# A change to a kernel

A Trainium2 kernel in raw Bass. Each change is traced through the code before it is run; then its result is given, and at the end why.

## The inputs

From the reference program:

~~~python
kernel_name = 'mk_macaron_d1_jaxref_r4_ecbefa'
_drawn_inputs = setup_inputs
def setup_inputs(seed: int=0):
    np.random.seed(seed)
    _w = jnp.asarray
    def _L0_attn_setup():
        import jax, jax.numpy as jnp
        import numpy as np
        EPS = 1.1920929e-07
        def _rms(x):
            return x * jax.lax.rsqrt(jnp.mean(x * x, axis=-1, keepdims=True) + EPS)
        key = jax.random.key(seed)
        k0, k1, k2, k3 = jax.random.split(key, 4)
        B, S, D, DFF = (4, 512, 512, 2048)
        x = jax.random.normal(k0, (B, S, D), dtype=jnp.float32)
        w_qkv = jax.random.normal(k1, (3 * D, D), dtype=jnp.float32) * 0.02
        w_swiglu = jax.random.normal(k2, (2 * DFF, D), dtype=jnp.float32) * 0.02
        w_out = jax.random.normal(k3, (D, DFF), dtype=jnp.float32) * 0.02
        return {'x': x, 'w_qkv': w_qkv, 'w_swiglu': w_swiglu, 'w_out': w_out}
    _L0_attn_in = _L0_attn_setup()
    def _L0_ffn_setup():
        import jax, jax.numpy as jnp
        import numpy as np
        K = 2
        SCALING = 16.0 / 16.0
        key = jax.random.key(seed)
        ks = jax.random.split(key, 7)
        B, T, D, O, E, R = (2, 1024, 512, 512, 8, 16)
        return {'x': jax.random.normal(ks[0], (B, T, D), dtype=jnp.float32), 'W': jax.random.normal(ks[1], (O, D), dtype=jnp.float32) * (1.0 / np.sqrt(D)), 'b': jax.random.normal(ks[2], (O,), dtype=jnp.float32) * 0.02, 'lora_A': jax.random.normal(ks[3], (E, R, D), dtype=jnp.float32) * (1.0 / np.sqrt(D)), 'lora_B': jax.random.normal(ks[4], (E, O, R), dtype=jnp.float32) * 0.02, 'gate_w': jax.random.normal(ks[5], (E, D), dtype=jnp.float32) * 0.02, 'gate_b': jax.random.normal(ks[6], (E,), dtype=jnp.float32) * 0.02}
    _L0_ffn_in = _L0_ffn_setup()
    _d = {'L0_attn_x': _L0_attn_in['x'], 'L0_attn_w_qkv': _L0_attn_in['w_qkv'], 'L0_attn_w_swiglu': _L0_attn_in['w_swiglu'], 'L0_attn_w_out': _L0_attn_in['w_out'], 'L0_ffn_W': _L0_ffn_in['W'], 'L0_ffn_b': _L0_ffn_in['b'], 'L0_ffn_lora_A': _L0_ffn_in['lora_A'], 'L0_ffn_lora_B': _L0_ffn_in['lora_B'], 'L0_ffn_gate_w': _L0_ffn_in['gate_w'], 'L0_ffn_gate_b': _L0_ffn_in['gate_b']}
    _x0 = _d['L0_attn_x']
    _d['L0_attn_x'] = jax.random.normal(jax.random.fold_in(jax.random.key(seed), 1), (4, 1024, 512), dtype=_x0.dtype)
    del _x0
    return _d
def setup_inputs(seed=0):
    import zlib
    import numpy as np
    out = dict(_drawn_inputs(seed))
    spreads = {}
    factors = {'L0_attn_w_qkv': 8.0,
     'L0_attn_w_swiglu': 8.0,
     'L0_attn_w_out': 8.0,
     'L0_ffn_b': 4.645,
     'L0_ffn_gate_b': 23.551}
    for name, (base, spread) in spreads.items():
        noise = np.random.default_rng([zlib.crc32(name.encode()), seed]).standard_normal(out[name].shape)
        drawn = base * np.exp(spread * noise) if base else spread * noise
        out[name] = jnp.asarray(drawn.astype(out[name].dtype))
    for name, factor in factors.items():
        out[name] = (out[name] * factor).astype(out[name].dtype)
    return out
~~~

## The kernel

This version passes the check below.

~~~python
from contextlib import ExitStack
import numpy as np
import concourse.bass as bass
from concourse import mybir
from concourse.alu_op_type import AluOpType as ALU
F32 = mybir.dt.float32
F32R = mybir.dt.float32r
U32 = mybir.dt.uint32
ACT = mybir.ActivationFunctionType
P = 128
D = 512
KT = D // P
E, R = 8, 16
ER = E * R
AG = ER + E
DFF = 2048
NF = DFF // P
TOKENS = 4096
SEQ = 1024
CHUNK = 512
TPC = CHUNK // P
NCH = TOKENS // CHUNK
CPS = SEQ // CHUNK
LN_EPS = 1e-5
RMS_EPS = 1.1920929e-07
SUM_EPS = 1e-6
O_AG = 0
O_B = O_AG + KT * AG
O_W = O_B + D
O_K = O_W + KT * D
O_V = O_K + KT * D
O_Q = O_V + KT * D
RES = O_Q + KT * D
PIECES = 8
PIECE = RES // PIECES
assert PIECE * PIECES == RES and PIECES % 2 == 0
REC = 2 * D + D
PART = 512
STEPS = (
    "gate act_gate T1 out_a LN3a hi0 hi1 hi2 lo0 lo1 lo2 up act_up AG1 low out_b SK LN3b",
    "gate act_gate TG1 out_a T3 hi0 hi1 hi2 lo0 lo1 lo2 up act_up low WB1 out_b LN2b AG3",
    "gate act_gate T2 out_a hi0 hi1 hi2 lo0 lo1 lo2 up act_up low TG3 K V out_b Q LN1a",
    "gate act_gate TW out_a TWV hi0 hi1 hi2 lo0 up act_up TE lo1 lo2 low out_b LN1b RA RB Y WB3 DN3",
)
FIRST_STEP = "out_a T1 out_b hi0 hi1 hi2 lo0 lo1 gate act_gate AG1 up act_up lo2 low LN3a SK LN3b"
STAGE1 = ("SK", "LN1a", "LN1b", "T1", "AG1", "TG1", "WB1", "LN2b", "T2", "K", "V", "Q", "TW", "TWV", "TE",
          "RA", "RB", "Y")
TAIL = range(3, 3 + TPC)
STAGE3 = {piece.format(k): (piece.format(""), k)
          for k in TAIL for piece in ("LN{}a", "LN{}b", "T{}", "AG{}", "TG{}", "WB{}", "DN{}")}
TAIL_STEPS = ("out_a LN3a out_b LN3b LN4a T3 LN4b LN5a T4 LN5b LN6a AG3 T5 LN6b TG3 T6 AG4 AG5 WB3 TG4 "
              "AG6 DN3 WB4 TG5 WB5 DN4 TG6 WB6 DN5 DN6")
def chunk_items(with1, with3, first=False):
    for f in range(NF):
        for name in (STEPS[f % TPC] if f else FIRST_STEP).split():
            if name in STAGE1 and not with1 and not (name == "SK" and f == 0):
                continue
            if name in STAGE3 and not with3 or first and f == 0 and name in ("out_a", "out_b"):
                continue
            yield name, f, f // TPC
def build_program(nc, x, resident, stream, half_bias, gate_bias, consts, out):
    with ExitStack() as ctx:
        def sb(name, shape, dt=F32):
            return ctx.enter_context(nc.sbuf_tensor(name, shape, dt))
        def bank(name):
            return ctx.enter_context(nc.psum_tensor(name, [P, 512], F32))
        def sem(name):
            return ctx.enter_context(nc.semaphore(name))
        res_hi, res_lo = sb("res_hi", [P, RES], F32R), sb("res_lo", [P, RES], F32R)
        raw = [sb(f"raw{i}", [P, REC]) for i in range(2)]
        rec_hi = [sb(f"rec_hi{i}", [P, REC], F32R) for i in range(2)]
        rec_lo = [sb(f"rec_lo{i}", [P, REC], F32R) for i in range(2)]
        bias_raw = sb("bias_raw", [P, D])
        gbias = sb("gbias", [P, E])
        const = sb("const", [P, 2 * P + E])
        ident, ones, iota = const[:, 0:P], const[:, P:2 * P], const[:, 2 * P:2 * P + E]
        minus_half = sb("minus_half", [P, 2])
        x0 = [sb(f"x0_{i}", [P, D]) for i in range(2)]
        x1 = sb("x1", [P, D])
        skip = [[sb(f"skip{p}_{t}", [P, D]) for t in range(TPC)] for p in range(2)]
        y_hi = [sb(f"y_hi{p}", [P, KT, CHUNK], F32R) for p in range(2)]
        y_lo = [sb(f"y_lo{p}", [P, KT, CHUNK], F32R) for p in range(2)]
        w_tok, wv_tok, eq_tok = sb("w_tok", [P, D]), sb("wv_tok", [P, D]), sb("eq_tok", [P, D])
        cum_w, cum_wv, yf = sb("cum_w", [P, D]), sb("cum_wv", [P, D]), sb("yf", [P, D])
        carry_w, carry_wv = sb("carry_w", [P, KT]), sb("carry_wv", [P, KT])
        hid = sb("hid", [P, CHUNK])
        h_hi = [sb(f"h_hi{i}", [P, CHUNK], F32R) for i in range(2)]
        h_lo = [sb(f"h_lo{i}", [P, CHUNK], F32R) for i in range(2)]
        norm = {k: sb(f"norm{k}", [P, D]) for k in (1, 2, 3)}
        xt_hi = {k: sb(f"xt_hi{k}", [P, D], F32R) for k in (1, 2, 3)}
        xt_lo = {k: sb(f"xt_lo{k}", [P, D], F32R) for k in (1, 2, 3)}
        bn6 = {k: sb(f"bn6_{k}", [P, 6]) for k in (1, 2, *TAIL)}
        mv = {k: sb(f"mv{k}", [P, 2]) for k in (1, 2, *TAIL)}
        ve = {k: sb(f"ve{k}", [P, 2]) for k in (1, 2, *TAIL)}
        rs = {k: sb(f"rs{k}", [P, 2]) for k in (1, 2, *TAIL)}
        skip_ab = sb("skip_ab", [P, 2])
        lg = {k: sb(f"lg{k}", [P, E]) for k in (1, *TAIL)}
        top = {k: sb(f"top{k}", [P, 8]) for k in (1, *TAIL)}
        idx = {k: sb(f"idx{k}", [P, 8], U32) for k in (1, *TAIL)}
        idxf = {k: sb(f"idxf{k}", [P, 2]) for k in (1, *TAIL)}
        ex = {k: sb(f"ex{k}", [P, 1]) for k in (1, *TAIL)}
        gden = {k: sb(f"gden{k}", [P, 1]) for k in (1, *TAIL)}
        grec = {k: sb(f"grec{k}", [P, 1]) for k in (1, *TAIL)}
        second = {k: sb(f"second{k}", [P, E]) for k in (1, *TAIL)}
        gt = {k: sb(f"gt{k}", [P, E]) for k in (1, *TAIL)}
        gated = {k: sb(f"gated{k}", [P, ER]) for k in (1, 3)}
        gt_hi = {k: sb(f"gt_hi{k}", [P, P], F32R) for k in (1, 3)}
        gt_lo = {k: sb(f"gt_lo{k}", [P, P], F32R) for k in (1, 3)}
        for k, rows, at in ((4, norm[1], 0), (5, norm[2], 1), (6, w_tok, 2)):
            norm[k] = rows
            xt_hi[k], xt_lo[k] = y_hi[0][:, at, :], y_lo[0][:, at, :]
            gated[k] = (wv_tok, eq_tok, yf)[at][:, 0:ER]
            gt_hi[k], gt_lo[k] = y_hi[0][:, 3, at * P:(at + 1) * P], y_lo[0][:, 3, at * P:(at + 1) * P]
        qk_sum = {k: sb(f"{k}_sum", [P, 1]) for k in "kq"}
        qk_ms = {k: sb(f"{k}_ms", [P, 1]) for k in "kq"}
        qk_r = {k: sb(f"{k}_r", [P, 1]) for k in "kq"}
        q_neg = sb("q_neg", [P, 1])
        bank_g, bank_u = bank("bank_g"), bank("bank_u")
        bank_o = [bank(f"bank_o{t}") for t in range(TPC)]
        bank_x = [bank("bank_x0"), bank("bank_x1")]
        x0_, x1_ = bank_x
        BANK = {"T1": x0_, "AG1": x0_, "TG1": x0_, "WB1": x0_, "T2": x0_, "K": x0_, "V": x1_, "Q": x0_,
                "TW": x1_, "TWV": x0_, "TE": x1_}
        for name, (_, k) in STAGE3.items():
            BANK[name] = (x1_, x0_, bank_g, bank_u)[k - 3]
        EARLY = dict(BANK, T1=bank_o[0], AG1=bank_o[1], TG1=bank_o[2], WB1=bank_o[3], T2=bank_g, K=bank_u,
                     TW=bank_g, TWV=bank_u)
        def side_bank(name, f):
            return (EARLY if f < 0 else BANK)[name]
        S = {}
        for name in (
            "const_loaded", "bias_ready", "const_ready", "res_hi_ready", "res_lo_ready",
            "rec_hi_ready", "rec_lo_ready",
            *(f"{event}{k}" for k in (1, 2, *TAIL) for event in ("stats", "rstd", "norm", "xt_hi", "xt_lo")),
            *(f"t{k}_done" for k in (1, 2, *TAIL)),
            *(f"{event}{k}" for k in (1, *TAIL) for event in ("top", "ex", "gated", "gt_hi", "gt_lo")),
            *(f"{piece}{k}_done" for k in (1, *TAIL) for piece in ("ag", "tg", "wb")),
            "resid1", "resid3", "skip_ab_ready", "skip_ready", "x1_ready", "x3_ready",
            "k_done", "k_sum", "k_scale", "w_ready", "v_done", "wv_ready", "q_done", "q_sum", "q_scale",
            "eq_ready", "tw_done", "twv_done", "te_done", "cumw_ready", "cumwv_ready", "den_ready",
            "yf_ready", "yhi_ready", "ylo_ready",
            "g_done", "u_done", "tanh_ready", "gate_used", "h_ready", "hhi_ready", "hlo_ready", "out_done",
            "x2_ready",
            *(f"ln{k}_order" for k in (1, 2, *TAIL)), *(f"gate{k}_order" for k in (1, *TAIL)),
            "sum_order", "y_order",
            *(f"pool{k}_order" for k in (1, 2, *TAIL)), "poolk_order", "poolq_order",
        ):
            S[name] = sem(name)
        raw_loaded = [sem("raw0_loaded"), sem("raw1_loaded")]
        x_loaded = [sem("x0_loaded"), sem("x1_loaded")]
        out_stored = [sem(f"out_stored{t}") for t in range(TPC)]
        def after(eng, name, count):
            if not (isinstance(count, int) and count <= 0):
                eng.wait_ge(S[name], count)
        def apart(eng):
            eng.nop(nofuse=True)
        class Order:
            def __init__(self, eng, name, per, n):
                self.eng, self.sem, self.per, self.n, self.done = eng, S[name], per, n, 0
            def __call__(self, ins):
                ins.then_inc(self.sem, 1)
                self.done += 1
                assert self.done <= self.per
                self.eng.wait_ge(self.sem, self.n * self.per + self.done)
            def end(self):
                assert self.done == self.per, (self.done, self.per)
        def f32(ap):
            return ap.bitcast(F32)
        def sp_load_record(sp, f, ring):
            sp.dma_start(raw[ring][:, :], stream[f % NF]).then_inc(raw_loaded[ring], 16)
        def sp_item(sp, name, f, t, c, par):
            j, m = c + 1, 4 * (c - 1) + t
            last = isinstance(c, int) and c == NCH - 1
            if name == "gate" and not (last and f == NF - 1):
                after(sp, "rec_hi_ready", 3 * (NF * c + f + 1))
                after(sp, "rec_lo_ready", 3 * (NF * c + f + 1))
                sp_load_record(sp, f + 2, f % 2)
            elif name == "T1" and not (f < 0 and t == 0):
                sp_load_x(sp, 4 * j + t, t)
            elif name in STAGE3 and STAGE3[name][0] == "DN":
                after(sp, "x3_ready", m + 1)
                sp.dma_start(out[bass.ds(m * P, P), :], skip[1 - par][t][:, :]).then_inc(out_stored[t], 16)
        def sp_load_x(sp, n, t):
            after(sp, "x1_ready", n)
            sp.dma_start(x0[(t + 1) % 2][:, :], x[bass.ds((n + 1) * P, P), :]).then_inc(x_loaded[(t + 1) % 2], 16)
        def mm3(pe, acc, st_hi, st_lo, mv_hi, mv_lo, start, stop):
            pe.matmul(acc, st_hi, mv_hi, start=start, stop=False)
            pe.matmul(acc, st_hi, mv_lo, start=False, stop=False)
            return pe.matmul(acc, st_lo, mv_hi, start=False, stop=stop)
        def pe_transpose4(pe, b, src):
            for kt in range(KT):
                last = pe.transpose(b[:, kt * P:(kt + 1) * P], src[:, kt * P:(kt + 1) * P], ident)
            return last
        def pe_from_x(pe, k, acc, o, width, stop=True):
            for kt in range(KT):
                a, b = o + kt * width, o + (kt + 1) * width
                cols = slice(kt * P, (kt + 1) * P)
                last = mm3(pe, acc, xt_hi[k][:, cols], xt_lo[k][:, cols], res_hi[:, a:b], res_lo[:, a:b],
                           kt == 0, stop and kt == KT - 1)
            return last
        def res_need(end):
            return -(-end // PIECE)
        def pe_item(pe, name, f, t, c, par):
            n, m, F = 4 * (c + 1) + t, 4 * (c - 1) + t, NF * c + f
            ring = f % 2
            if name == "gate":
                if f == 0:
                    after(pe, "ylo_ready", 4 * (c + 1))
                after(pe, "rec_lo_ready", 3 * F + 1)
                after(pe, "gate_used", F)
                for kt in range(KT):
                    cols = slice(kt * P, (kt + 1) * P)
                    last = mm3(pe, bank_g[:, :], rec_hi[ring][:, cols], rec_lo[ring][:, cols],
                               y_hi[par][:, kt, :], y_lo[par][:, kt, :], kt == 0, kt == KT - 1)
                last.then_inc(S["g_done"], 1)
            elif name == "up":
                after(pe, "rec_lo_ready", 3 * F + 2)
                after(pe, "h_ready", F)
                for kt in range(KT):
                    cols = slice(D + kt * P, D + (kt + 1) * P)
                    last = mm3(pe, bank_u[:, :], rec_hi[ring][:, cols], rec_lo[ring][:, cols],
                               y_hi[par][:, kt, :], y_lo[par][:, kt, :], kt == 0, kt == KT - 1)
                last.then_inc(S["u_done"], 1)
            elif name in ("out_a", "out_b"):
                if name == "out_a":
                    after(pe, "rec_lo_ready", 3 * F + 3)
                    after(pe, "hlo_ready", F)
                    if f == 1:
                        after(pe, "x2_ready", 4 * c)
                for t2 in ((0, 1) if name == "out_a" else (2, 3)):
                    cols = slice(t2 * P, (t2 + 1) * P)
                    last = mm3(pe, bank_o[t2][:, :], h_hi[1 - ring][:, cols], h_lo[1 - ring][:, cols],
                               rec_hi[ring][:, 2 * D:REC], rec_lo[ring][:, 2 * D:REC], f == 1, f == 0)
                last.then_inc(S["out_done"], 1)
            elif name in STAGE1:
                pe_stage1(pe, name, n, m, f)
            elif name in STAGE3:
                pe_stage3(pe, *STAGE3[name], n, m)
        def pe_stage1(pe, name, n, m, f):
            if name not in BANK:
                return
            b = side_bank(name, f)
            if name == "T1":
                if f >= 0:
                    after(pe, "cumwv_ready", n)
                after(pe, "norm1", n + 1)
                pe_transpose4(pe, b, norm[1]).then_inc(S["t1_done"], 1)
            elif name == "AG1":
                pe.wait_ge(S["res_lo_ready"], res_need(O_B))
                after(pe, "xt_lo1", n + 1)
                pe_from_x(pe, 1, b[:, 0:AG], O_AG, AG).then_inc(S["ag1_done"], 1)
            elif name == "TG1":
                after(pe, "gated1", n + 1)
                pe.transpose(b[:, 0:P], gated[1][:, :], ident).then_inc(S["tg1_done"], 1)
            elif name == "WB1":
                pe.wait_ge(S["res_lo_ready"], res_need(O_K))
                after(pe, "gt_lo1", n + 1)
                pe_from_x(pe, 1, b[:, :], O_W, D, stop=False)
                mm3(pe, b[:, :], gt_hi[1][:, :], gt_lo[1][:, :], res_hi[:, O_B:O_W], res_lo[:, O_B:O_W],
                    False, True).then_inc(S["wb1_done"], 1)
            elif name == "T2":
                after(pe, "norm2", n + 1)
                pe_transpose4(pe, b, norm[2]).then_inc(S["t2_done"], 1)
            elif name == "K":
                pe.wait_ge(S["res_lo_ready"], res_need(O_V))
                after(pe, "xt_lo2", n + 1)
                after(pe, "cumwv_ready", n)
                pe_from_x(pe, 2, b[:, :], O_K, D).then_inc(S["k_done"], 1)
            elif name == "V":
                pe.wait_ge(S["res_lo_ready"], res_need(O_Q))
                after(pe, "den_ready", n)
                if not (isinstance(m, int) and m < 0):
                    after(pe, "gt_lo3", m + 1)
                pe_from_x(pe, 2, b[:, :], O_V, D).then_inc(S["v_done"], 1)
            elif name == "Q":
                pe.wait_ge(S["res_lo_ready"], PIECES)
                after(pe, "w_ready", n + 1)
                pe_from_x(pe, 2, b[:, :], O_Q, D).then_inc(S["q_done"], 1)
            elif name == "TW":
                after(pe, "wv_ready", n + 1)
                pe_transpose4(pe, b, w_tok).then_inc(S["tw_done"], 1)
            elif name == "TWV":
                if f >= 0:
                    after(pe, "eq_ready", n + 1)
                pe_transpose4(pe, b, wv_tok).then_inc(S["twv_done"], 1)
            elif name == "TE":
                after(pe, "cumw_ready", n + 1)
                if f < 0:
                    after(pe, "eq_ready", n + 1)
                pe_transpose4(pe, b, eq_tok).then_inc(S["te_done"], 1)
        def set_count(k, m):
            return m if k == 3 else 0
        def pe_stage3(pe, piece, k, n, m):
            if piece in ("LNa", "LNb"):
                return
            b, i = BANK[f"T{k}"], set_count(k, m)
            if piece == "T":
                if k == 3:
                    after(pe, "den_ready", min(n, TPC * NCH) if isinstance(n, int) else n)
                    after(pe, "x3_ready", m)
                after(pe, f"norm{k}", i + 1)
                pe_transpose4(pe, b, norm[k]).then_inc(S[f"t{k}_done"], 1)
            elif piece == "AG":
                after(pe, f"xt_lo{k}", i + 1)
                pe_from_x(pe, k, b[:, 0:AG], O_AG, AG).then_inc(S[f"ag{k}_done"], 1)
            elif piece == "TG":
                after(pe, f"gated{k}", i + 1)
                pe.transpose(b[:, 0:P], gated[k][:, :], ident).then_inc(S[f"tg{k}_done"], 1)
            elif piece == "WB":
                if not (isinstance(n, int) and n >= TPC * NCH):
                    after(pe, "den_ready", n + 1)
                after(pe, f"gt_lo{k}", i + 1)
                pe_from_x(pe, k, b[:, :], O_W, D, stop=False)
                mm3(pe, b[:, :], gt_hi[k][:, :], gt_lo[k][:, :], res_hi[:, O_B:O_W], res_lo[:, O_B:O_W],
                    False, True).then_inc(S[f"wb{k}_done"], 1)
        def act_item(act, name, f, t, c, par):
            n, m, F = 4 * (c + 1) + t, 4 * (c - 1) + t, NF * c + f
            ring = f % 2
            if name == "gate":
                after(act, "g_done", F + 1)
                after(act, "hlo_ready", F)
                act.activation(hid[:, :], bank_g[:, :], ACT.Tanh, scale=0.5).then_inc(S["tanh_ready"], 1)
            elif name == "act_up":
                after(act, "h_ready", F + 1)
                after(act, "out_done", 2 * (F - 1))
                act.activation(h_hi[ring][:, :], hid[:, :], ACT.Copy).then_inc(S["hhi_ready"], 1)
            elif name in ("hi0", "hi1", "hi2"):
                split_hi(act, int(name[-1]), 1 - ring, f + 1, F + 1, c)
            elif name in STAGE1:
                act_stage1(act, name, n, t, c, 1 - par, f)
            elif name in STAGE3:
                k = STAGE3[name][1]
                act_ffn(act, name, k, set_count(k, m), f)
            elif name.startswith("res"):
                i = int(name[3:])
                cols = slice(i * PIECE, (i + 1) * PIECE)
                act.wait_ge(raw_loaded[i % 2], 16 * (i // 2 + 1))
                act.activation(res_hi[:, cols], raw[i % 2][:, 0:PIECE], ACT.Copy).then_inc(S["res_hi_ready"], 1)
        def split_wait_ring(eng, part, F):
            if part == 0:
                after(eng, "g_done", F - 1)
            elif part == 1:
                after(eng, "u_done", F - 1)
            else:
                after(eng, "out_done", 2 * (F - 2))
        def raw_count(f, c):
            return 16 * (PIECES // 2 + NF // 2 * c + f // 2 + 1)
        def split_hi(act, part, ring, f, F, c):
            cols = slice(part * PART, (part + 1) * PART)
            if part == 0:
                act.wait_ge(raw_loaded[ring], raw_count(f, c))
            split_wait_ring(act, part, F)
            act.activation(rec_hi[ring][:, cols], raw[ring][:, cols], ACT.Copy).then_inc(S["rec_hi_ready"], 1)
        def act_ffn(act, name, k, n, f):
            if name == f"T{k}":
                after(act, f"t{k}_done", n + 1)
                after(act, f"wb{k}_done", n)
                act.activation(xt_hi[k][:, :], side_bank(name, f)[:, :], ACT.Copy).then_inc(S[f"xt_hi{k}"], 1)
            elif name == f"AG{k}":
                after(act, f"top{k}", n + 1)
                act.activation(ex[k][:, :], top[k][:, 0:1], ACT.Exp, bias=top[k][:, 1:2],
                               scale=-1.0).then_inc(S[f"ex{k}"], 1)
            elif name == f"TG{k}":
                after(act, f"tg{k}_done", n + 1)
                act.activation(gt_hi[k][:, :], side_bank(name, f)[:, 0:P], ACT.Copy).then_inc(S[f"gt_hi{k}"], 1)
        def act_stage1(act, name, n, t, c, par, f):
            act_ffn(act, name, 1, n, f)
            if name == "T2":
                after(act, "t2_done", n + 1)
                after(act, "q_done", n)
                act.activation(xt_hi[2][:, :], side_bank(name, f)[:, :], ACT.Copy).then_inc(S["xt_hi2"], 1)
            elif name in ("K", "Q"):
                k = name.lower()
                dst, gone, ready, sign = ((w_tok, "tw_done", "w_ready", 1) if k == "k" else
                                          (eq_tok, "te_done", "eq_ready", -1))
                after(act, f"{k}_done", n + 1)
                after(act, gone, n)
                act.activation(dst[:, :], side_bank(name, f)[:, :], ACT.Square,
                               accum_out=qk_sum[k][:, :]).then_inc(S[f"{k}_sum"], 1)
                after(act, f"{k}_scale", n + 1)
                act.activation(dst[:, :], side_bank(name, f)[:, :], ACT.Exp,
                               scale=(qk_r["k"] if sign > 0 else q_neg)[:, 0:1]).then_inc(S[ready], 1)
            elif name == "Y":
                after(act, "yf_ready", n + 1)
                after(act, "u_done", NF * c)
                act.activation(y_hi[par][:, :, t * P:(t + 1) * P], yf[:, :].rearrange("p (k m) -> p k m", k=KT),
                               ACT.Copy).then_inc(S["yhi_ready"], 1)
        def dve_item(dve, name, f, t, c, par):
            n, m, F = 4 * (c + 1) + t, 4 * (c - 1) + t, NF * c + f
            ring = f % 2
            if name == "act_gate":
                after(dve, "tanh_ready", F + 1)
                o = Order(dve, "gate_used", 1, F)
                o(dve.scalar_tensor_tensor(out=hid[:, :], in0=hid[:, :], scalar=1.0, in1=bank_g[:, :],
                                           op0=ALU.add, op1=ALU.mult))
                o.end()
            elif name == "act_up":
                after(dve, "u_done", F + 1)
                dve.tensor_tensor(hid[:, :], hid[:, :], bank_u[:, :], ALU.mult).then_inc(S["h_ready"], 1)
            elif name == "low":
                after(dve, "hhi_ready", F + 1)
                dve.tensor_tensor(h_lo[ring][:, :], hid[:, :], f32(h_hi[ring][:, :]),
                                  ALU.subtract).then_inc(S["hlo_ready"], 1)
            elif name in ("out_a", "out_b"):
                if f == 0:
                    after(dve, "out_done", 2 * F - (1 if name == "out_a" else 0))
                    after(dve, "skip_ready", NF // 4 * c)
                    for t2 in ((0, 1) if name == "out_a" else (2, 3)):
                        sk = skip[1 - par][t2]
                        dve.scalar_tensor_tensor(out=sk[:, :], in0=bank_o[t2][:, :], scalar=0.5, in1=sk[:, :],
                                                 op0=ALU.mult, op1=ALU.add).then_inc(S["x2_ready"], 1)
            elif name in ("lo0", "lo1", "lo2"):
                split_lo(dve, int(name[-1]), 1 - ring, F + 1)
            elif name in STAGE1:
                dve_stage1(dve, name, n, t, c, 1 - par, f)
            elif name in STAGE3:
                dve_stage3(dve, name, *STAGE3[name], m, t, 1 - par, f)
            elif name.startswith("res"):
                i = int(name[3:])
                cols = slice(i * PIECE, (i + 1) * PIECE)
                after(dve, "res_hi_ready", i + 1)
                dve.tensor_tensor(res_lo[:, cols], raw[i % 2][:, 0:PIECE], f32(res_hi[:, cols]),
                                  ALU.subtract).then_inc(S["res_lo_ready"], 1)
        def split_lo(dve, part, ring, F):
            cols = slice(part * PART, (part + 1) * PART)
            after(dve, "rec_hi_ready", 3 * F + part + 1)
            split_wait_ring(dve, part, F)
            dve.tensor_tensor(rec_lo[ring][:, cols], raw[ring][:, cols], f32(rec_hi[ring][:, cols]),
                              ALU.subtract).then_inc(S["rec_lo_ready"], 1)
        def dve_ffn(dve, name, k, n, f):
            if name == f"T{k}":
                after(dve, f"xt_hi{k}", n + 1)
                dve.tensor_tensor(xt_lo[k][:, :], side_bank(name, f)[:, :], f32(xt_hi[k][:, :]),
                                  ALU.subtract).then_inc(S[f"xt_lo{k}"], 1)
            elif name == f"AG{k}":
                dve_gating(dve, k, n, side_bank(name, f))
            elif name == f"TG{k}":
                after(dve, f"gt_hi{k}", n + 1)
                dve.tensor_tensor(gt_lo[k][:, :], side_bank(name, f)[:, 0:P], f32(gt_hi[k][:, :]),
                                  ALU.subtract).then_inc(S[f"gt_lo{k}"], 1)
        def dve_gating(dve, k, n, b):
            order, base = S[f"gate{k}_order"], 7 * n
            after(dve, f"ag{k}_done", n + 1)
            dve.tensor_tensor(lg[k][:, :], b[:, ER:AG], gbias[:, :], ALU.add).then_inc(order, 1)
            dve.wait_ge(order, base + 1)
            apart(dve)
            dve.max(top[k][:, :], lg[k][:, :]).then_inc(S[f"top{k}"], 1)
            after(dve, f"top{k}", n + 1)
            apart(dve)
            dve.max_index(idx[k][:, :], top[k][:, :], lg[k][:, :]).then_inc(order, 1)
            dve.wait_ge(order, base + 2)
            dve.tensor_copy(idxf[k][:, :], idx[k][:, 0:2]).then_inc(order, 1)
            after(dve, f"ex{k}", n + 1)
            dve.tensor_scalar(gden[k][:, :], ex[k][:, :], 1.0, None, ALU.add).then_inc(order, 1)
            dve.wait_ge(order, base + 3)
            dve.tensor_scalar(second[k][:, :], iota, idxf[k][:, 1:2], ex[k][:, :],
                              ALU.is_equal, ALU.mult).then_inc(order, 1)
            dve.wait_ge(order, base + 4)
            dve.reciprocal(grec[k][:, :], gden[k][:, :]).then_inc(order, 1)
            dve.wait_ge(order, base + 5)
            dve.scalar_tensor_tensor(out=gt[k][:, :], in0=iota, scalar=idxf[k][:, 0:1], in1=second[k][:, :],
                                     op0=ALU.is_equal, op1=ALU.add).then_inc(order, 1)
            dve.wait_ge(order, base + 7)
            after(dve, f"tg{k}_done", n)
            dve.scalar_tensor_tensor(out=gated[k][:, :].rearrange("p (e r) -> p e r", e=E),
                                     in0=b[:, 0:ER].rearrange("p (e r) -> p e r", e=E), scalar=grec[k][:, 0:1],
                                     in1=gt[k][:, :].unsqueeze(2).to_broadcast([P, E, R]),
                                     op0=ALU.mult, op1=ALU.mult).then_inc(S[f"gated{k}"], 1)
        def dve_stats(dve, k, n, src):
            o = Order(dve, f"ln{k}_order", 1, n)
            o(dve.bn_stats(bn6[k][:, :], src))
            apart(dve)
            dve.bn_aggr(mv[k][:, :], bn6[k][:, :]).then_inc(S[f"stats{k}"], 1)
        def dve_norm(dve, k, n, src):
            after(dve, f"rstd{k}", n + 1)
            after(dve, f"t{k}_done", n)
            col = 1 if k == 2 else 0
            dve.tensor_scalar(norm[k][:, :], src, mv[k][:, 0:1], rs[k][:, col:col + 1],
                              ALU.subtract, ALU.mult).then_inc(S[f"norm{k}"], 1)
        def XCOUNT(n, t):
            return 8 * (n - t % 2) + 16
        def dve_stage1(dve, name, n, t, c, par, f):
            j = c + 1
            x_next = x0[(t + 1) % 2][:, :]
            dve_ffn(dve, name, 1, n, f)
            if name == "LN1a":
                dve.wait_ge(x_loaded[(t + 1) % 2], XCOUNT(n + 1, t + 1))
                dve_stats(dve, 1, n + 1, x_next)
            elif name == "LN1b":
                dve_norm(dve, 1, n + 1, x_next)
            if name == "WB1":
                after(dve, "wb1_done", n + 1)
                after(dve, "resid1", n + 1)
                dve.scalar_tensor_tensor(out=x1[:, :], in0=side_bank(name, f)[:, :], scalar=0.5, in1=x0[t % 2][:, :],
                                         op0=ALU.mult, op1=ALU.add).then_inc(S["x1_ready"], 1)
                after(dve, "x1_ready", n + 1)
                dve_stats(dve, 2, n, x1[:, :])
            elif name == "LN2b":
                dve_norm(dve, 2, n, x1[:, :])
            elif name == "SK":
                chunk, par_s, t_s = (j, par, t - 1) if t else (c, 1 - par, TPC - 1)
                if not (isinstance(chunk, int) and chunk < 2):
                    dve.wait_ge(out_stored[t_s], 16 * (chunk - 1))
                after(dve, "skip_ab_ready", n)
                apart(dve)
                dve.tensor_scalar(skip[par_s][t_s][:, :], x1[:, :], skip_ab[:, 0:1], skip_ab[:, 1:2],
                                  ALU.mult, ALU.subtract).then_inc(S["skip_ready"], 1)
            elif name == "T2":
                after(dve, "xt_hi2", n + 1)
                dve.tensor_tensor(xt_lo[2][:, :], side_bank(name, f)[:, :], f32(xt_hi[2][:, :]),
                                  ALU.subtract).then_inc(S["xt_lo2"], 1)
            elif name == "V":
                after(dve, "v_done", n + 1)
                after(dve, "w_ready", n + 1)
                after(dve, "twv_done", n)
                dve.tensor_tensor(wv_tok[:, :], w_tok[:, :], side_bank(name, f)[:, :], ALU.mult).then_inc(S["wv_ready"], 1)
            elif name == "TW":
                after(dve, "tw_done", n + 1)
                dve_scan(dve, n, 0, cum_w, carry_w, side_bank(name, f), SUM_EPS, t == 0 and par % CPS == 0, "cumw_ready")
            elif name == "TWV":
                after(dve, "twv_done", n + 1)
                dve_scan(dve, n, 1, cum_wv, carry_wv, side_bank(name, f), 0.0, t == 0 and par % CPS == 0,
                         "cumwv_ready")
            elif name == "TE":
                after(dve, "te_done", n + 1)
                dve.scalar_tensor_tensor(out=yf[:, :], in0=side_bank(name, f)[:, :], scalar=1.0, in1=cum_w[:, :],
                                         op0=ALU.add, op1=ALU.mult).then_inc(S["den_ready"], 1)
            elif name == "RA":
                after(dve, "den_ready", n + 1)
                dve.reciprocal(yf[:, 0:D // 2], yf[:, 0:D // 2])
            elif name == "RB":
                o = Order(dve, "y_order", 1, n)
                o(dve.reciprocal(yf[:, D // 2:D], yf[:, D // 2:D]))
                dve.tensor_tensor(yf[:, :], yf[:, :], cum_wv[:, :], ALU.mult).then_inc(S["yf_ready"], 1)
                o.end()
            elif name == "Y":
                after(dve, "yhi_ready", n + 1)
                dve.tensor_tensor(y_lo[par][:, :, t * P:(t + 1) * P], yf[:, :].rearrange("p (k m) -> p k m", k=KT),
                                  f32(y_hi[par][:, :, t * P:(t + 1) * P]), ALU.subtract).then_inc(S["ylo_ready"], 1)
        def dve_scan(dve, n, which, cum, carry, b, start, fresh, ready):
            for kt in range(KT):
                cols = slice(kt * P, (kt + 1) * P)
                last = dve.tensor_tensor_scan(cum[:, cols], ones, b[:, cols],
                                              start if fresh else carry[:, kt:kt + 1], ALU.mult, ALU.add)
            last.then_inc(S[ready], 1)
            dve.wait_ge(S[ready], n + 1)
            dve.tensor_copy(carry[:, :].unsqueeze(2),
                            cum[:, :].rearrange("p (k m) -> p k m", k=KT)[:, :, P - 1:P]).then_inc(S["sum_order"], 1)
            dve.wait_ge(S["sum_order"], 2 * n + which + 1)
        def dve_stage3(dve, name, piece, k, m, t, par, f):
            sk, i = skip[par][t], set_count(k, m)
            if piece == "LNa":
                after(dve, "x2_ready", m + 1)
                dve_stats(dve, k, i, sk[:, :])
            elif piece == "LNb":
                dve_norm(dve, k, i, sk[:, :])
            dve_ffn(dve, name, k, i, f)
            if piece == "DN":
                after(dve, f"wb{k}_done", i + 1)
                after(dve, "resid3", m + 1)
                dve.scalar_tensor_tensor(out=sk[:, :], in0=BANK[name][:, :], scalar=0.5, in1=sk[:, :],
                                         op0=ALU.mult, op1=ALU.add).then_inc(S["x3_ready"], 1)
        def pool_item(pool, name, f, t, c, par):
            n, m = 4 * (c + 1) + t, 4 * (c - 1) + t
            if name in STAGE1:
                pool_stage1(pool, name, n, t)
            elif name in STAGE3 and STAGE3[name][0] == "LNa":
                k = STAGE3[name][1]
                pool_rstd(pool, k, set_count(k, m))
            elif name in STAGE3 and STAGE3[name][0] == "T":
                k = STAGE3[name][1]
                after(pool, f"norm{k}", set_count(k, m) + 1)
                sk = skip[1 - par][t]
                pool.tensor_tensor(sk[:, :], sk[:, :], bias_raw[:, :], ALU.add).then_inc(S["resid3"], 1)
        def pool_rstd(pool, k, n):
            o = Order(pool, f"pool{k}_order", 1, n)
            after(pool, f"stats{k}", n + 1)
            apart(pool)
            o(pool.tensor_scalar(ve[k][:, 0:1], mv[k][:, 1:2], LN_EPS, 1.0, ALU.add, ALU.mult))
            pool.tensor_tensor(rs[k][:, 0:1], ve[k][:, 0:1], minus_half[:, 0:1], ALU.pow).then_inc(S[f"rstd{k}"], 1)
        def pool_stage1(pool, name, n, t):
            if name == "LN1a":
                pool_rstd(pool, 1, n + 1)
            elif name == "T1":
                after(pool, "norm1", n + 1)
                x = x0[t % 2]
                pool.tensor_tensor(x[:, :], x[:, :], bias_raw[:, :], ALU.add).then_inc(S["resid1"], 1)
            elif name == "WB1":
                o = Order(pool, "pool2_order", 1, n)
                after(pool, "stats2", n + 1)
                apart(pool)
                pool.tensor_scalar(ve[2][:, 0:1], mv[2][:, 1:2], LN_EPS, 1.0, ALU.add, ALU.mult)
                apart(pool)
                o(pool.tensor_scalar(ve[2][:, 1:2], mv[2][:, 1:2], 1.0 + RMS_EPS, RMS_EPS * LN_EPS,
                                     ALU.mult, ALU.add))
                pool.tensor_tensor(rs[2][:, :], ve[2][:, :], minus_half[:, :], ALU.pow).then_inc(S["rstd2"], 1)
                after(pool, "rstd2", n + 1)
                apart(pool)
                pool.tensor_scalar(skip_ab[:, 0:1], rs[2][:, 0:1], 1.0, 1.0, ALU.add, ALU.mult)
                pool.tensor_tensor(skip_ab[:, 1:2], rs[2][:, 0:1], mv[2][:, 0:1], ALU.mult).then_inc(S["skip_ab_ready"], 1)
                o.end()
            elif name in ("K", "Q"):
                k = name.lower()
                o = Order(pool, f"pool{k}_order", 1 if k == "k" else 2, n)
                after(pool, f"{k}_sum", n + 1)
                apart(pool)
                o(pool.tensor_scalar(qk_ms[k][:, :], qk_sum[k][:, :], 1.0 / D, RMS_EPS, ALU.mult, ALU.add))
                root = pool.tensor_tensor(qk_r[k][:, :], qk_ms[k][:, :], minus_half[:, 0:1], ALU.pow)
                if k == "k":
                    root.then_inc(S["k_scale"], 1)
                else:
                    o(root)
                    apart(pool)
                    pool.tensor_scalar(q_neg[:, :], qk_r[k][:, :], -1.0, 1.0, ALU.mult, ALU.mult)\
                        .then_inc(S["q_scale"], 1)
                o.end()
        def whole(eng, item, fori):
            for name in ("res0", "T1", "res1", "res2", "AG1", "LN1a", "TG1", "LN1b", "res3", "res4", "res5",
                         "WB1", "res6", "LN2b", "res7"):
                item(eng, name, -1, 0, -1, 1)
            for t in range(TPC + 1):
                for name, ahead in (("T2", 0), ("T1", 1), ("TE", -1), ("K", 0), ("SK", 1), ("RA", -1), ("LN1a", 1),
                                    ("AG1", 1), ("V", 0), ("TG1", 1), ("LN1b", 1), ("TW", 0), ("RB", -1),
                                    ("WB1", 1), ("Y", -1), ("Q", 0), ("TWV", 0), ("LN2b", 1)):
                    if 0 <= t + ahead < TPC:
                        item(eng, name, -1, t + ahead, -1, 1)
            if item is act_item or item is dve_item:
                for name in ("hi0", "hi1", "hi2", "lo0", "lo1", "lo2"):
                    item(eng, name, -1, TPC - 1, 0, 1)
            def chunk(c, par, **which):
                for name, f, t in chunk_items(**which):
                    item(eng, name, f, t, c, par)
            chunk(0, 0, with1=True, with3=False, first=True)
            chunk(1, 1, with1=True, with3=True)
            with fori(0, (NCH - 4) // 2) as pair:
                chunk(pair * 2 + 2, 0, with1=True, with3=True)
                chunk(pair * 2 + 3, 1, with1=True, with3=True)
            chunk(NCH - 2, 0, with1=True, with3=True)
            chunk(NCH - 1, 1, with1=False, with3=True)
            for name in TAIL_STEPS.split():
                item(eng, name, 0, STAGE3[name][1] - 3 if name in STAGE3 else 0, NCH, 0)
        block = ctx.enter_context(nc.Block())
        @block.sync
        def _(sp):
            sp.dma_start(x0[0][:, :], x[0:P, :]).then_inc(x_loaded[0], 16)
            sp.dma_start(const[:, :], consts).then_inc(S["const_loaded"], 16)
            sp.dma_start(bias_raw[:, :], half_bias).then_inc(S["const_loaded"], 16)
            sp.dma_start(gbias[:, :], gate_bias).then_inc(S["const_loaded"], 16)
            sp_load_x(sp, 0, 0)
            for i in range(PIECES):
                after(sp, "res_hi_ready", i - 1)
                after(sp, "res_lo_ready", i - 1)
                sp.dma_start(raw[i % 2][:, 0:PIECE], resident[i]).then_inc(raw_loaded[i % 2], 16)
            for i in range(2):
                after(sp, "res_hi_ready", PIECES - 1 + i)
                after(sp, "res_lo_ready", PIECES - 1 + i)
                sp_load_record(sp, i, i)
            whole(sp, sp_item, sp.Fori)
            for t in range(TPC):
                sp.wait_ge(out_stored[t], 16 * NCH)
        @block.gpsimd
        def _(pool):
            pool.memset(minus_half[:, :], -0.5).then_inc(S["const_ready"], 1)
            pool.wait_ge(S["const_ready"], 1)
            pool.wait_ge(S["bias_ready"], 1)
            pool_rstd(pool, 1, 0)
            whole(pool, pool_item, pool.Fori)
        @block.scalar
        def _(act):
            whole(act, act_item, act.Fori)
        @block.vector
        def _(dve):
            dve.wait_ge(S["const_loaded"], 48)
            dve.tensor_scalar(bias_raw[:, :], bias_raw[:, :], 0.5, None, ALU.mult).then_inc(S["bias_ready"], 1)
            dve.wait_ge(x_loaded[0], 16)
            dve_stats(dve, 1, 0, x0[0][:, :])
            dve_norm(dve, 1, 0, x0[0][:, :])
            whole(dve, dve_item, dve.Fori)
        @block.tensor
        def _(pe):
            pe.wait_ge(S["const_loaded"], 48)
            whole(pe, pe_item, pe.Fori)
def kernel(L0_attn_x, L0_attn_w_qkv, L0_attn_w_swiglu, L0_attn_w_out, L0_ffn_W, L0_ffn_b, L0_ffn_lora_A,
           L0_ffn_lora_B, L0_ffn_gate_w, L0_ffn_gate_b):
    import concourse.bacc as bacc
    from concourse.bass_utils import run_bass_kernel_spmd
    def arr(a):
        return np.asarray(a)
    def by_k(w):
        o, i = w.shape
        return w.T.reshape(i // P, P, o).transpose(1, 0, 2).reshape(P, -1)
    xs = arr(L0_attn_x).reshape(TOKENS, D)
    ag = np.concatenate([arr(L0_ffn_lora_A).reshape(ER, D), arr(L0_ffn_gate_w)], 0)
    lora_b = arr(L0_ffn_lora_B).transpose(0, 2, 1).reshape(ER, D)
    wq, wk, wv = (arr(L0_attn_w_qkv)[i * D:(i + 1) * D] for i in range(3))
    resident = np.concatenate([by_k(ag), lora_b, by_k(arr(L0_ffn_W)), by_k(wk), by_k(wv), by_k(wq)], 1)
    resident = np.ascontiguousarray(resident.reshape(P, PIECES, PIECE).transpose(1, 0, 2))
    up, gate = arr(L0_attn_w_swiglu)[:DFF], arr(L0_attn_w_swiglu)[DFF:]
    w_out = arr(L0_attn_w_out).T
    stream = np.stack([
        np.concatenate([by_k(gate[f * P:(f + 1) * P]), by_k(up[f * P:(f + 1) * P]),
                        w_out[(f - 1) % NF * P:((f - 1) % NF + 1) * P]], 1) for f in range(NF)])
    arrays = {
        "x_rows": np.ascontiguousarray(np.concatenate([xs, xs[:P]], 0)),
        "resident": resident,
        "stream": np.ascontiguousarray(stream),
        "bias": np.ascontiguousarray(np.broadcast_to(arr(L0_ffn_b), (P, D))),
        "gate_bias": np.ascontiguousarray(np.broadcast_to(arr(L0_ffn_gate_b), (P, E))),
        "consts": np.concatenate([np.eye(P, dtype=np.float32), np.ones((P, P), np.float32),
                                  np.tile(np.arange(E, dtype=np.float32), (P, 1))], 1),
    }
    nc = bacc.Bacc("TRN2", target_bir_lowering=False, num_devices=1, dynamic_dma_scratch_size=8192)
    args = [nc.dram_tensor(name, a.shape, F32, kind="ExternalInput").ap() for name, a in arrays.items()]
    out = nc.dram_tensor("out_rows", (TOKENS, D), F32, kind="ExternalOutput").ap()
    build_program(nc, *args, out)
    got = run_bass_kernel_spmd(nc, [arrays], core_ids=[0]).results[0]["out_rows"]
    return got.reshape(L0_attn_x.shape)
~~~

## The check

Each version is built for the chip and then run in the instruction-level simulator with its race detector on. The run must end, and the outputs must be finite and agree with the reference within bounds. A version can fail by a data race, a semaphore race, a deadlock, NaN or inf, wrong values, a read of memory that it has not written, or a refusal by the build. The simulator fills memory that was never written with NaN and refuses most reads of bytes that still belong to an earlier tile. The race detector takes semaphore waits and drains, with what follows from them, as order. Queue order serves between TensorE's matmuls and transposes, except in the row-tile case below; on another engine it does not order a compute instruction's write after an earlier compute instruction's read, whatever the distance. It also counts as data races, when nothing orders them, two engines on one PSUM bank and 32-partition quadrant, reads included; two matmuls from different row tiles of one tiling mode into one bank and quadrant; and two Pool instructions in which different Q7 cores both read or both write the same 16 partitions, the cores being counted from each operand's start partition. A wait on an engine's compute instruction covers its earlier compute instructions. Most reads of SBUF or PSUM bytes last written under another tensor's name are refused, padding included.

## Change 1, to the kernel above

~~~diff
--- before.py
+++ after.py
@@ -38,7 +38,7 @@
 PART = 512
 STEPS = (
     "gate act_gate T1 out_a LN3a hi0 hi1 hi2 lo0 lo1 lo2 up act_up AG1 low out_b SK LN3b",
-    "gate act_gate TG1 out_a T3 hi0 hi1 hi2 lo0 lo1 lo2 up act_up low WB1 out_b LN2b AG3",
+    "gate act_gate TG1 out_a hi0 hi1 hi2 lo0 lo1 lo2 up act_up low T3 WB1 out_b LN2b AG3",
     "gate act_gate T2 out_a hi0 hi1 hi2 lo0 lo1 lo2 up act_up low TG3 K V out_b Q LN1a",
     "gate act_gate TW out_a TWV hi0 hi1 hi2 lo0 up act_up TE lo1 lo2 low out_b LN1b RA RB Y WB3 DN3",
 )
@@ -164,6 +164,10 @@
                 self.eng.wait_ge(self.sem, self.n * self.per + self.done)
             def end(self):
                 assert self.done == self.per, (self.done, self.per)
+        def y_half(par, t, half):
+            kts, toks = slice(half * KT // 2, (half + 1) * KT // 2), slice(t * P, (t + 1) * P)
+            return (y_hi[par][:, kts, toks], yf[:, :].rearrange("p (k m) -> p k m", k=KT)[:, kts, :],
+                    y_lo[par][:, kts, toks])
         def f32(ap):
             return ap.bitcast(F32)
         def sp_load_record(sp, f, ring):
@@ -205,10 +209,12 @@
             ring = f % 2
             if name == "gate":
                 if f == 0:
-                    after(pe, "ylo_ready", 4 * (c + 1))
+                    after(pe, "ylo_ready", 2 * TPC * (c + 1) - 1)
                 after(pe, "rec_lo_ready", 3 * F + 1)
                 after(pe, "gate_used", F)
                 for kt in range(KT):
+                    if f == 0 and kt == KT // 2:
+                        after(pe, "ylo_ready", 2 * TPC * (c + 1))
                     cols = slice(kt * P, (kt + 1) * P)
                     last = mm3(pe, bank_g[:, :], rec_hi[ring][:, cols], rec_lo[ring][:, cols],
                                y_hi[par][:, kt, :], y_lo[par][:, kt, :], kt == 0, kt == KT - 1)
@@ -277,10 +283,15 @@
                 after(pe, "w_ready", n + 1)
                 pe_from_x(pe, 2, b[:, :], O_Q, D).then_inc(S["q_done"], 1)
             elif name == "TW":
-                after(pe, "wv_ready", n + 1)
+                if f < 0:
+                    after(pe, "w_ready", n + 1)
+                else:
+                    after(pe, "wv_ready", n + 1)
                 pe_transpose4(pe, b, w_tok).then_inc(S["tw_done"], 1)
             elif name == "TWV":
-                if f >= 0:
+                if f < 0:
+                    after(pe, "wv_ready", n + 1)
+                else:
                     after(pe, "eq_ready", n + 1)
                 pe_transpose4(pe, b, wv_tok).then_inc(S["twv_done"], 1)
             elif name == "TE":
@@ -380,11 +391,13 @@
                 after(act, f"{k}_scale", n + 1)
                 act.activation(dst[:, :], side_bank(name, f)[:, :], ACT.Exp,
                                scale=(qk_r["k"] if sign > 0 else q_neg)[:, 0:1]).then_inc(S[ready], 1)
-            elif name == "Y":
-                after(act, "yf_ready", n + 1)
-                after(act, "u_done", NF * c)
-                act.activation(y_hi[par][:, :, t * P:(t + 1) * P], yf[:, :].rearrange("p (k m) -> p k m", k=KT),
-                               ACT.Copy).then_inc(S["yhi_ready"], 1)
+            elif name in ("RA", "RB"):
+                half = "RA RB".split().index(name)
+                after(act, "yf_ready", 2 * n + half + 1)
+                if half == 0:
+                    after(act, "u_done", NF * c)
+                dst, src, _ = y_half(par, t, half)
+                act.activation(dst, src, ACT.Copy).then_inc(S["yhi_ready"], 1)
         def dve_item(dve, name, f, t, c, par):
             n, m, F = 4 * (c + 1) + t, 4 * (c - 1) + t, NF * c + f
             ring = f % 2
@@ -527,16 +540,19 @@
                                          op0=ALU.add, op1=ALU.mult).then_inc(S["den_ready"], 1)
             elif name == "RA":
                 after(dve, "den_ready", n + 1)
-                dve.reciprocal(yf[:, 0:D // 2], yf[:, 0:D // 2])
+                dve_y(dve, n, 0)
             elif name == "RB":
-                o = Order(dve, "y_order", 1, n)
-                o(dve.reciprocal(yf[:, D // 2:D], yf[:, D // 2:D]))
-                dve.tensor_tensor(yf[:, :], yf[:, :], cum_wv[:, :], ALU.mult).then_inc(S["yf_ready"], 1)
-                o.end()
+                dve_y(dve, n, 1)
             elif name == "Y":
-                after(dve, "yhi_ready", n + 1)
-                dve.tensor_tensor(y_lo[par][:, :, t * P:(t + 1) * P], yf[:, :].rearrange("p (k m) -> p k m", k=KT),
-                                  f32(y_hi[par][:, :, t * P:(t + 1) * P]), ALU.subtract).then_inc(S["ylo_ready"], 1)
+                for half in range(2):
+                    after(dve, "yhi_ready", 2 * n + half + 1)
+                    hi, src, lo = y_half(par, t, half)
+                    dve.tensor_tensor(lo, src, f32(hi), ALU.subtract).then_inc(S["ylo_ready"], 1)
+        def dve_y(dve, n, half):
+            cols = slice(half * D // 2, (half + 1) * D // 2)
+            dve.reciprocal(yf[:, cols], yf[:, cols]).then_inc(S["y_order"], 1)
+            dve.wait_ge(S["y_order"], 2 * n + half + 1)
+            dve.tensor_tensor(yf[:, cols], yf[:, cols], cum_wv[:, cols], ALU.mult).then_inc(S["yf_ready"], 1)
         def dve_scan(dve, n, which, cum, carry, b, start, fresh, ready):
             for kt in range(KT):
                 cols = slice(kt * P, (kt + 1) * P)
@@ -615,15 +631,17 @@
                         .then_inc(S["q_scale"], 1)
                 o.end()
         def whole(eng, item, fori):
-            for name in ("res0", "T1", "res1", "res2", "AG1", "LN1a", "TG1", "LN1b", "res3", "res4", "res5",
-                         "WB1", "res6", "LN2b", "res7"):
+            for name in ("res0", "T1", "res1", "res2", "AG1", "LN1a", "TG1", "LN1b", "res3", "res4", "WB1",
+                         "res5", "LN2b", "res6"):
                 item(eng, name, -1, 0, -1, 1)
             for t in range(TPC + 1):
                 for name, ahead in (("T2", 0), ("T1", 1), ("TE", -1), ("K", 0), ("SK", 1), ("RA", -1), ("LN1a", 1),
                                     ("AG1", 1), ("V", 0), ("TG1", 1), ("LN1b", 1), ("TW", 0), ("RB", -1),
-                                    ("WB1", 1), ("Y", -1), ("Q", 0), ("TWV", 0), ("LN2b", 1)):
+                                    ("WB1", 1), ("Y", -1), ("Q", 0), ("LN2b", 1), ("TWV", 0)):
                     if 0 <= t + ahead < TPC:
                         item(eng, name, -1, t + ahead, -1, 1)
+                    if (name, t) == ("T1", 0):
+                        item(eng, f"res{PIECES - 1}", -1, 0, -1, 1)
             if item is act_item or item is dve_item:
                 for name in ("hi0", "hi1", "hi2", "lo0", "lo1", "lo2"):
                     item(eng, name, -1, TPC - 1, 0, 1)
~~~

### Trace

1. The hunks in order.
   - STEPS line 2: T3 moves from after out_a to after low. It touches bank_x1, norm3, xt_hi3, xt_lo3, t3_done, resid3 and skip.
   - `y_half`: a new helper that slices y_hi, yf and y_lo by KT halves.
   - PE gate at f=0: waits on ylo_ready at 8(c+1)-1, then at 8(c+1) before kt=2.
   - PE TW and TWV for f<0: TW waits w_ready, TWV waits wv_ready.
   - ACT: the Y copy becomes two halves in RA and RB, with yf_ready and yhi_ready at two per tile.
   - DVE: RA and RB through `dve_y`, and Y in two halves; y_order, yf_ready and ylo_ready become two per tile.
   - Prologue: WB1 ahead of res5, LN2b ahead of res6, res7 after T1 of tile 1, LN2b ahead of TWV.

2. T3 move: does another piece use bank_x1 between the old place and the new? Besides T3 and AG3, the only pieces of step 1 on a side bank are TG1 and WB1, both on x0. T3 still waits `den_ready` n (the previous tile's TE read), `x3_ready` m and norm3, whose LN3b is in step 0. AG3 stays at the end of step 1, and V waits `gt_lo3`. Engine orders: PE up, T3, WB1; ACT act_up, T3; DVE low, T3, WB1; Pool T3, WB1. ACT waits t3_done and DVE waits xt_hi3, and neither feeds back to PE's T3. No cycle appears.

3. Half geometry. `half * KT // 2` gives 0:2 and 2:4; `half * D // 2` gives 0:256 and 256:512. With 128 columns per kt these are the same columns of yf. The destination y_hi[par][:, 0:2, toks] has shape [128,2,128], equal to the source. ACT writes F32R in SBUF and DVE reads it through bitcast, at legal operand places.

4. Does `dve_y` read only finished data? The reciprocal increments y_order, and the wait at 2n+half+1 gives 1 and 2 for tile 0, 33 and 34 for n=16, 63 and 64 for n=31. The total is 64, so nothing is short. The multiply in RA now reads cum_wv earlier than before. In the main step TWV precedes RA; in the prologue TWV(t) is in trip t and RA(t) in trip t+1. `dve_scan` waits its own ready count and sum_order, so cum_wv is complete.

5. Could ACT's half-0 copy meet DVE's half-1 work in yf? ACT reads columns 0:256 after yf_ready 2n+1; RB touches 256:512 only. Except after the last tile, the next overwrite of yf is TE. DVE's Y waits yhi_ready 2n+1 and 2n+2, which closes ACT's reads. Y's own reads on DVE need more than queue order: in the main steps the next tile's TW scan, waited on cumw_ready, follows Y, and in the prologue TWV(t) follows Y(t-1) and waits cumwv_ready. Each wait covers DVE's earlier instructions before the next TE. TWV's overwrite of cum_wv is likewise behind Y's wait on yhi_ready, which follows yf_ready of RB.

6. Are y_hi and y_lo overwritten under PE? Chunk c writes the buffer last read by chunk c-1. ACT waits `u_done` 16c in half 0, and half 1 comes later on the same queue. DVE's y_lo writes follow through yhi_ready. In the prologue c=-1 makes the count negative and no wait is needed, as nothing has read the buffer.

7. PE gate counts. For c=0 the waits are 7 and 8; the prologue gives four tiles times two, so 8. For c=3 they are 31 and 32; for c=7, 63 and 64, met by the last stage-1 chunk. Only DVE increments ylo_ready, half 0 before half 1, and the Trainium skill's VectorE page together with its PSUM page makes that queue strict FIFO. Value 8(c+1)-1 therefore means all tiles' kt 0 and 1 are done. kt 2 and 3 sit behind the second wait. No other piece writes bank_g in the pause: only k=5 does, in the tail. For c=0, bank_g's earlier TW reads precede DVE's Y(3), so 7 covers them.

8. TW for f<0 waits only w_ready. Its bank is bank_g, which held T2(t). ACT's w_ready follows k_done, and PE's K waited `xt_lo2`, so both T2 reads are over. w_tok is written by then.
   The lost edge is DVE V's read of w_tok, which tw_done no longer implies. ACT's K(t+1) overwrites w_tok after `k_done` n+1 and tw_done n. PE's K(t+1) waits xt_lo2 n+1, and DVE's T2(t+1) comes after V(t) on that queue, so V(t) is finished by that wait. For the first main K the same chain holds. The edge is restored through k_done.

9. TWV for f<0 waits wv_ready and writes bank_u, which held K(t). ACT's Square and Exp reads end at w_ready, which V waited for, so wv_ready covers them. wv_tok is rewritten only after twv_done. TE in x1 waits cumw_ready, later than V's read of x1 on DVE.

10. LN2b(t+1) ahead of TWV(t): PE's T2(t+1) waits norm2, which no longer covers the TWV scan. T2 uses bank_g, whose reader is TW(t), and that still precedes LN2b on DVE. bank_u is next written by K(t+1), which waits `cumwv_ready` n, the TWV scan itself. norm2's overwrite waits t2_done. At the last trip PE's up in chunk 0 follows the ylo_ready waits, so bank_u is free too.

11. Prologue resident pieces. O_B=544, O_K=3104, O_V=5152, O_Q=7200, RES=9248, PIECE=1156. The needs are AG1 1, WB1 3, K 5, V 7, Q 8. Before WB1, res0 to res4 are queued, so 5; DVE's WB1 waits wb1_done, which needs 3 and gt_lo1, already issued. res5 and res6 precede the loop, so V's 7 is met.
   res7 follows T2(0) and T1(1) on ACT and DVE. T2(0) needs norm2 from LN2b; T1(1) needs norm1 from the earlier LN1b, and wb1_done 1. Neither needs piece 8. SP loads piece 7 after res counts of 6, then records after 7 and 8, then x row 2 after x1_ready 1. LN1a(1), which needs that row, follows res7 on DVE. No circle forms.

12. Remaining orders in a trip: ACT runs T2, T1, K, RA, AG1, TG1, RB, Q; DVE runs T2, T1, TE, SK, RA, LN1a, AG1, V, TG1, LN1b, TW, RB, WB1, Y, LN2b, TWV. ACT's RA(t-1) waits DVE's RA(t-1), whose TE needs eq_ready of Q(t-1), one trip back. DVE's Y waits ACT's RB, which precedes Q. Each wait points backward. PE's first main T1 in x0 follows TE(3), which waited eq_ready, so Q(3)'s reads are done.

13. Weighing. Nothing found stays open. The riskiest access is ACT K's overwrite of w_tok once TW no longer waits wv_ready; `after(pe, "xt_lo2", n + 1)` in K closes it. The split ylo_ready counts agree over all chunks. The forecast is a pass.

Verdict before the run: it passes the check (chance of passing: 90 in 100).

### Result

The version passed the check.

## Why change 1 passed

A near version failed with a data race:

~~~text
RaceCondition: Single-core race (core 0)
WRITE(wv_tok) without proper synchronization with prior op READ(wv_tok) which is PE instruction #329, but this WRITE is only synchronized with PE instructions through #312.
Prior Instruction I-9714 :  PE Matmult out=[dt.float32@bank_u_set:[[512, 128], [1, 128]]] in=[dt.float32@const_set:[[264, 128], [1, 128]], dt.float32@wv_tok_set:[[512, 128], [1, 128]]] start_tensor_calc=True stop_tensor_calc=True is_transpose=True tile_size=(128, 128) tile_position=(0, 0) 
[cut]
~~~

From that version to this one:

~~~diff
--- before.py
+++ after.py
@@ -290,5 +290,7 @@
                 pe_transpose4(pe, b, w_tok).then_inc(S["tw_done"], 1)
             elif name == "TWV":
-                if f >= 0:
+                if f < 0:
+                    after(pe, "wv_ready", n + 1)
+                else:
                     after(pe, "eq_ready", n + 1)
                 pe_transpose4(pe, b, wv_tok).then_inc(S["twv_done"], 1)
~~~

The weakest place is the prologue `TWV`. Change 1 lets `TW` for `f < 0` wait on `w_ready` instead of `wv_ready`, so PE order behind `TW` no longer places `TWV` after DVE's write of `wv_tok` in `V`. The new `after(pe, "wv_ready", n + 1)` in `TWV` restores that order.

The near version lacks exactly this line. Its message names a write of `wv_tok` and an earlier PE transpose of `wv_tok` into `bank_u`. The writer is DVE's `V`, the only writer in the prologue. That write waits `v_done`, `w_ready` and the previous `twv_done`, none of which covers this tile's `TWV`.

The tile is likely 3. For tiles 0 to 2, PE's `WB1` of the next tile stands before `TWV` and waits `gt_lo1`, incremented by DVE's `TG1` after that `V`. Tile 3 has no `WB1` ahead. After `V` come 4 `TW` transposes, 12 `Q` matmuls, then the first `TWV` transpose: 17 instructions on, as #312 to #329 are, if each counts one. `Q` waits only `w_ready` and the full resident count, so nothing else holds `TWV`.

The deciding rule is in the message: a write that no wait orders after another engine's earlier read of the same bytes is a race.

On a chip. No chip run of this version is shown, and a pass in the simulator leaves that open.

The trace in hindsight. The forecast was right. Step 9 comes nearest the deciding edge but credits `wv_ready` only with ending `bank_u` reads and never says that it places `V`'s write of `wv_tok` before the transposes.

Step 7 is false in "only k=5 does": `EARLY` also gives `bank_g` to `T2` and `TW`, in the prologue. It also credits strict FIFO to the VectorE page, whose printed text does not state it; the PSUM page does.

Step 13 ranks `w_tok` riskiest, a judgement that the near run does not bear out: the race it shows is on `wv_tok`, with `TWV`'s own wait as the guard.

The pass settles the split counts, the moved `T3` and the resident order for the simulator only. No step rested on left-out lines.

To carry over. When a wait is relaxed on one PE piece, list the later PE pieces that leaned on it through queue order and check each one's operands for a wait of its own. Include the last tile, where a look-ahead piece that supplied the order by chance is absent.
